# A change to a kernel

A Trainium2 kernel in raw Bass. Each change is traced through the code before it is run; then its result is given, and at the end why.

## The inputs

From the reference program:

~~~python
kernel_name = 'mk_conv_attn_hybrid_d2_conv_nhwc768_r4_8cf580'
~~~

The reference program's inputs, by name, type and shape:

~~~text
x: float32 [4, 16, 16, 192]
L0_conv_in_proj_w: float32 [192, 192]
L0_conv_conv_w: float32 [96, 1, 3, 3]
L0_conv_conv_b: float32 [96]
L0_conv_x_proj_w: float32 [4, 44, 96]
L0_conv_dt_projs_w: float32 [4, 96, 12]
L0_conv_dt_projs_b: float32 [4, 96]
L0_conv_A_logs: float32 [384, 16]
L0_conv_Ds: float32 [384]
L0_conv_out_norm_g: float32 [96]
L0_conv_out_norm_b: float32 [96]
L0_conv_out_proj_w: float32 [192, 96]
L1_attn_w_qkv: float32 [576, 192]
L1_attn_b_qkv: float32 [576]
L1_attn_w_proj: float32 [192, 192]
L1_attn_b_proj: float32 [192]
L1_attn_projection: float32 [64, 16]
L1_ffn_Wq: float32 [192, 192]
L1_ffn_bq: float32 [192]
L1_ffn_Wk: float32 [192, 192]
L1_ffn_bk: float32 [192]
L1_ffn_Wv: float32 [192, 192]
L1_ffn_bv: float32 [192]
L1_ffn_Wr: float32 [192, 12]
L1_ffn_br: float32 [12]
L1_ffn_Wo: float32 [192, 192]
L1_ffn_bo: float32 [192]
L1_ffn_ln_g: float32 [192]
L1_ffn_ln_b: float32 [192]
~~~

## The kernel

This version passes the check below. Parts that the changes do not touch are left out, as marked.

~~~python
from contextlib import ExitStack
import concourse.bass as bass
from concourse import mybir
F32 = mybir.dt.float32
BF16 = mybir.dt.bfloat16
ALU = mybir.AluOpType
ACT = mybir.ActivationFunctionType
AX_X = mybir.AxisListType.X
P = 128
IMAGES, SIDE, CH = 4, 16, 192
L = SIDE * SIDE
HALVES = 2
IMG = IMAGES // HALVES
TOK = IMG * L
TILES = TOK // P
CK = CH // 2
DI, NS, RANK, DIRS = 96, 16, 12, 4
GRP = P // NS
UNITS = DI // GRP
CHUNK = 32
CHUNKS = DI // CHUNK
PER_CHUNK = CHUNK // GRP
XROWS = RANK + 2 * NS
GN_SIZE = CH // 32
HEADS, HD, FEAT, TOPK = 12, 16, 64, 6
HPC = CK // HD
PAIRS = HEADS // 2
KERNEL_EPS = 0.001
RING = 3
SLOTS = 3
STATE_SLOTS = 4
Y_LAG = 3
SOFTPLUS_LINEAR = 40.0
SERIES_BELOW = 0.0025
LAG = 1
PRE_RAW = -3
PRE_CLIP = -2
PRE_EXP = -1
PRE_SERIES = 0
PRE_LN = 0
PRE_MAX = 1
PRE_INP = 2
PRE_HI = (2, 3)
PRE_REST = (4, 5)
PRE_MID = (5, 6)
PRE_LO = (6, 7)
PRE_B = 6
PRE_C = 8
LOG_MAX = 82.0
CONST2 = 3 + 1 + HPC + TOPK
ONES = 7
STAGGER = (1,3)
BESIDE_SECOND = 56
ADD_Y = 3
ACC_ROWS = IMG * (SIDE + 2) - 2
SCANS = HALVES * DIRS
SLOT_COUNT = SCANS * UNITS
FINAL_RING = 8
ATTN_STEPS = (["yT", "yn", "gT", "o", "tn", "tT", "q0", "q1", "q2", "kv00", "kv01", "kv10", "kv11", "cx", "at", "aT",
               "p", "un", "hT", "lg", "cr"])
FFN_STEPS = ["wqk", "wv", "fq", "fk", "fv"] + [f"h{j}" for j in range(TOPK + 2)] + ["cT", "fo", "rn"]
WEIGHT_STEPS = (["w_out", "w_pbd"] + [f"w_qk{i}{rc}{c}" for i in range(2) for rc in range(2) for c in range(2)]
                + ["w_v", "w_proj", "w_f0", "w_f1", "w_f2"])
PE_COST = {"q0": 2.4, "q1": 2.4, "q2": 2.4, "kv00": 2.3, "kv01": 2.3, "kv10": 2.3, "kv11": 2.3, "cx": 3, "at": 3.5, "wqk": 2,
           "wv": 2, "fq": 2.4, "fk": 2.4, "fv": 2, "o": 3, "p": 3, "lg": 4, "h0": 3, "h1": 3.5, "h2": 3.5, "h3": 3.5, "h4": 3.5, "h5": 3.5}
PE_COST_ELSE = 1.5
NO_PRODUCT = {"yn", "tn", "un", "rn", "conv0", "conv1", "silu"}
def staggered(steps, pair, behind):
    return [(steps[i - late], n) for i in range(len(steps) + behind) for n, late in zip(pair, (0, behind))
            if 0 <= i - late < len(steps)]
def side_work():
    beside = [[] for _ in range(SLOT_COUNT)]
    for at, step in ((1, "xh"), (3, "conv0"), (4, "conv1"), (6, "silu"), (8, "z")):
        beside[at].append((step, 1))
    for i, step in enumerate(WEIGHT_STEPS):
        beside[12 + 2 * i].append((step, 0))
    order = staggered(ATTN_STEPS + FFN_STEPS, (0, 1), STAGGER[0])
    first = DIRS * UNITS + 5
    with_costs = [PE_COST.get(step, PE_COST_ELSE) for step, _ in order[:BESIDE_SECOND]]
    done = 0.0
    for u in range(first, SLOT_COUNT):
        while order and done < sum(with_costs) * (u + 1 - first) / (SLOT_COUNT - first) - 1e-6:
            done += PE_COST.get(order[0][0], PE_COST_ELSE)
            beside[u].append(order.pop(0))
    second = staggered(ATTN_STEPS + FFN_STEPS, (2, 3), STAGGER[1])
    attn, second = second[:2 * len(order)], second[2 * len(order):]
    rest = []
    while attn:
        rest += attn[:2] + order[:1]
        attn, order = attn[2:], order[1:]
    rest += order + second
    return beside, rest
def products(step, n):
    if step in NO_PRODUCT:
        return []
    if step in WEIGHT_STEPS:
        return [step]
    if step[0] == "h" and step[1:].isdigit():
        j = int(step[1:])
        return [f"pt{n}{j - 1}"] * (0 < j <= TOPK) + [f"pv{n}{j - 2}"] * (j > 1) + [f"s{n}{j}"] * (j < TOPK)
    return [f"{step}_{n}"]
def preparing(u, at):
    n = (u - at) // UNITS + 1
    if u == 0 and at < 0:
        return 1
    return n if (u - at) % UNITS == 0 and 1 <= n < SCANS and (at >= 0 or n > 1) else None
def ring_plan():
    beside, rest = side_work()
    names = ["w_in", "w_xp", "w_dt", "w_fold", "w_alog", "gm", "gv", "xh_0", "z_0", "d0", "B0", "C0"]
# ... lines 110 to 114 left out
        for part, at in (("B", PRE_B), ("C", PRE_C)):
# ... lines 116 to 120 left out
    plan, held = {}, [0] * FINAL_RING
    for i, name in enumerate(names):
        at = i % RING if i < early else (i - early) % FINAL_RING
# ... lines 124 to 126 left out
def hybrid_kernel(nc, x, in_proj_w, conv_w, conv_b, x_proj_w, dt_w, dt_b, A_logs, Ds, norm_g, norm_b, out_proj_w,
# ... lines 128 to 131 left out
    with ExitStack() as ctx:
        ctx.enter_context(nc.allow_non_contiguous_dma(reason="small parameter vectors"))
        def sb(name, shape, dt=F32):
            return ctx.enter_context(nc.sbuf_tensor(name, shape, dt))
        def shared(name, *tenants):
            def words(shape, dt):
                n = 1
                for d in shape[1:]:
                    n *= d
                return n * (2 if dt == BF16 else 4) // 4
            room = sb(name, [P, max(sum(words(*t) for t in tenant) for tenant in tenants)])
            views = []
            for tenant in tenants:
                at = 0
                for shape, dt in tenant:
                    ap = room[0:shape[0], at:at + words(shape, dt)]
                    at += words(shape, dt)
                    if dt == BF16:
                        ap = ap.bitcast(BF16)
                    dims = "abcde"[:len(shape) - 1]
                    if len(dims) > 1:
                        ap = ap.rearrange(f"p ({' '.join(dims)}) -> p {' '.join(dims)}",
                                          **{d: shape[1 + i] for i, d in enumerate(dims)})
                    views.append(ap)
            return views
        def sem(name):
            return ctx.enter_context(nc.semaphore(name))
        step_bc = [ctx.enter_context(nc.psum_tensor(f"step_bc{i}", [P, TOK], F32)) for i in range(2)]
        inp_bc = [ctx.enter_context(nc.psum_tensor(f"inp_bc{i}", [P, TOK], F32)) for i in range(2)]
        y_acc = ctx.enter_context(nc.psum_tensor("y_acc", [P, TOK], F32))
        banks = [ctx.enter_context(nc.psum_tensor(f"ring{i}", [P, TOK], F32)) for i in range(RING)]
        banks += step_bc + inp_bc + [y_acc]
        def bank(name):
            return banks[ring[name][1]]
        x_tok = sb("x_tok", [P, HALVES * TILES, CH])
        opw = sb("opw", [CK, 2, DI])
        cw = sb("cw", [DI, 9])
        cb = sb("cb", [DI, 2])
        dtb = sb("dtb", [DI, DIRS])
        dsk = sb("dsk", [DI, DIRS])
        gb = sb("gb", [P, 4, CH])
        proj = sb("proj", [FEAT, HD])
        wr = sb("wr", [CK + 1, 2, HEADS])
        wo = sb("wo", [CK, 2, CH])
        ident = sb("ident", [P, P])
        avg6 = sb("avg6", [CK, CK])
        band = sb("band", [P, 2 * DI - GRP])
        spread = sb("spread", [DI, PER_CHUNK, P], BF16)
        dmatch = sb("dmatch", [CK, HD])
        tri = sb("tri", [1, HEADS, HEADS])
        slot_no = sb("slot_no", [CK, TOPK])
        neg_half = sb("neg_half", [P, 8])
        a_log = sb("a_log", [P, DIRS * UNITS])
        a_neg = sb("a_neg", [P, DIRS * UNITS])
        outT = sb("outT", [DI, CH])
        dsum = sb("dsum", [DI, 1])
        qw = sb("qw", [CK + 1, 2, HEADS * FEAT])
        kvw = sb("kvw", [CK + 1, 2, 2, HPC * FEAT + CK])
        pjT = sb("pjT", [CK + 1, 2, CH])
        fT = sb("fT", [CK, 3, 2, CH + 1])
        qkvw, pjw, fw, kp = shared("room_a", [([CK, 6, CH + 1], F32), ([CK, 2, CH + 1], F32), ([CK, 3, 2, CH], F32)],
                                   [([P, TILES, HEADS * FEAT], F32)])
        xnT, irep, prep, pmask, qp, gt, eq, eqt, valr = shared(
            "room_b", [([CK, 2, HALVES * TOK], F32), ([FEAT, HPC, FEAT], F32), ([FEAT, HPC, HD], F32), ([CK, HPC, FEAT], F32)],
            [([P, PAIRS, TOK], F32)], [([1, HEADS, HEADS], F32)] * 3 + [([1, IMG, 3 * HEADS, HD], F32)])
        acc, hn = shared("room_e", [([DI, ACC_ROWS, SIDE], F32)], [([P, TILES, CH], F32)])
        inT, dtT, yn = shared("room_f", [([CK, 2, CH], F32), ([RANK, DIRS, DI], F32)], [([P, TILES, DI], F32)])
        inw, xpw, dtw, alog, ze, tn = shared("room_h", [([DI, 2, CH], F32), ([XROWS, DIRS, DI], F32), ([DI, DIRS, RANK], F32),
                                                        ([DIRS * UNITS, P], F32)], [([P, TILES, DI], F32)],
                                             [([P, TILES, CH], F32)])
        sg, gT = shared("room_i", [([DI, TOK], F32)], [([DI, TOK], F32)])
        prob, probT = ([sb(f"{name}{i}", [P, 2, 2, L]) for i in range(IMG)] for name in ("prob", "probT"))
        fq = [sb("fq0", [P, 2, L])]
        fk = [sb(f"fk{i}", [P, 2, L]) for i in range(IMG)]
        fv, cx = ([sb(f"{name}{i}", [P, 2, CK]) for i in range(IMG)] for name in ("fv", "cx"))
        wsv = [sb(f"wsv{i}", [CK + 1, 2, CK]) for i in range(IMG)]
        wos = [sb(f"wos{i}", [CK + 1, CH]) for i in range(IMG)]
        xpad, wsel1 = shared("room_w", [([DI, IMG, SIDE + 2, SIDE + 2], F32)], [([CK + 1, 2, 2, TOPK * 2 * HD], F32)])
        wsel = [sb("wsel0", [CK + 1, 2, 2, TOPK * 2 * HD]), wsel1]
        pbd, cT0 = shared("room_j", [([CK, HPC * FEAT], F32)], [([CK + 1, L], F32)])
        cT = [cT0, sb("cT1", [CK + 1, L])]
        stack = sb("stack", [DI, 2, CHUNKS, 2 * TOK], BF16)
        b_rep = sb("b_rep", [P, 2, TOK])
        c_rep = sb("c_rep", [P, 2, TOK])
        pre_w = sb("pre_w", [DI, DIRS, DI + 2 * P])
# ... lines 217 to 231 left out
        res = later[:, n:2 * n].rearrange("p (t c) -> p t c", t=TILES)
# ... lines 233 to 250 left out
        tT = sb("tT", [CK + 1, 2, TOK])
# ... lines 252 to 257 left out
        rank = sb("rank", [1, IMG, HEADS])
# ... lines 259 to 267 left out
        S = {n: sem("s_" + n) for n in (
# ... lines 269 to 280 left out
        beside, rest = side_work()
        def fetched(eng, name):
            eng.wait_ge(S["filled"], ring[name][0] + 1)
        def reuse(eng, name):
            _, at, held = ring[name]
            if held:
                eng.wait_ge(free[at], held)
        def taken(eng, name):
            eng.wait_ge(freed(name), ring[name][2] + 1)
        def freed(name):
            return free[ring[name][1]]
        def key_count(n, step):
            return 4 * (n // IMG) + 2 * int(step[2]) + int(step[3]) + 1
        block = ctx.enter_context(nc.Block())
        @block.sync
        def _(sp):
            for h in range(HALVES):
                sp.dma_start(x_tok[:, h * TILES:(h + 1) * TILES, :], x_d[:, h * TILES:(h + 1) * TILES, :]).then_inc(S["x"][h], 16)
            sp.dma_start(inw[:], in_proj_w.rearrange("(o p) c -> p o c", p=DI)).then_inc(S["w_in"], 16)
            sp.dma_start(xpw[:], x_proj_w.rearrange("k r c -> r k c")).then_inc(S["w_xp"], 16)
            sp.dma_start(dtw[:], dt_w.rearrange("k c r -> c k r")).then_inc(S["w_xp"], 16)
            sp.dma_start(alog[:], A_logs.rearrange("(g c) n -> g (c n)", c=GRP)).then_inc(S["w_alog"], 16)
            sp.dma_start(cw[:], conv_w.rearrange("c a y x -> c (a y x)")).then_inc(S["w_small"], 16)
            sp.dma_start(cb[:, 0:1], conv_b.rearrange("(c a) -> c a", a=1)).then_inc(S["w_small"], 16)
            sp.dma_start(dtb[:], dt_b.rearrange("k c -> c k")).then_inc(S["w_small"], 16)
            sp.dma_start(dsk[:], Ds.rearrange("(k c) -> c k", c=DI)).then_inc(S["w_small"], 16)
            sp.dma_start(opw[:], out_proj_w.rearrange("(o p) c -> p o c", p=CK)).then_inc(S["w_in"], 16)
            for i, v in enumerate((norm_g, norm_b)):
                sp.dma_start(gb[:, i, 0:DI], v.rearrange("(a c) -> a c", a=1).to_broadcast([P, DI])).then_inc(S["w_gb"], 16)
            for i, v in enumerate((ln_g, ln_b)):
                sp.dma_start(gb[:, 2 + i, :], v.rearrange("(a c) -> a c", a=1).to_broadcast([P, CH])).then_inc(S["w_gb"], 16)
            sp.dma_start(qkvw[:, :, 0:CH], w_qkv.rearrange("(o p) c -> p o c", p=CK)).then_inc(S["w_qkv"], 16)
            sp.dma_start(qkvw[:, :, CH], b_qkv.rearrange("(o p) -> p o", p=CK)).then_inc(S["w_qkv"], 16)
            sp.dma_start(proj[:], projection).then_inc(S["w_qkv"], 16)
            sp.dma_start(pjw[:, :, 0:CH], w_proj.rearrange("(o p) c -> p o c", p=CK)).then_inc(S["w_proj"], 16)
            sp.dma_start(pjw[:, :, CH], b_proj.rearrange("(o p) -> p o", p=CK)).then_inc(S["w_proj"], 16)
            for i, (w, b) in enumerate(((Wq, bq), (Wk, bk), (Wv, bv))):
                sp.dma_start(fw[:, i, :, :], w.rearrange("(o p) c -> p o c", p=CK)).then_inc(S["w_ffn"], 16)
                sp.dma_start(fT[:, i, :, CH], b.rearrange("(o p) -> p o", p=CK)).then_inc(S["w_ffn"], 16)
            sp.dma_start(wr[0:CK, :, :], Wr.rearrange("(o p) c -> p o c", p=CK)).then_inc(S["w_wo"], 16)
            sp.dma_start(wr[CK:CK + 1, 1, :], br.rearrange("(a c) -> a c", a=1)).then_inc(S["w_wo"], 16)
            sp.dma_start(wo[:], Wo.rearrange("(o p) c -> p o c", p=CK)).then_inc(S["w_wo"], 16)
            for i in range(IMG):
                sp.dma_start(wos[i][CK:CK + 1, :], bo.rearrange("(a c) -> a c", a=1)).then_inc(S["w_bo"], 16)
            for n in range(SCANS):
                if n >= 2:
                    sp.wait_ge(S["bc_inp"], UNITS * (n - 1))
                for part, (src, s) in enumerate(((hi, "hi"), (mid, "mid"), (lo, "lo"))):
                    sp.wait_ge(S[s], 2 * (n + 1))
                    for j in range(CHUNKS):
                        sp.dma_start(stack[CHUNK * part:CHUNK * (part + 1), n % 2, j, :],
                                     src[CHUNK * j:CHUNK * (j + 1), :, :]).then_inc(S["stack"], 16)
            for n in range(IMAGES):
                h, b = n // IMG, n % IMG
                sp.wait_ge(S["fin"], n + 1)
                sp.dma_start(out_d[:, 2 * n:2 * n + 2, :], res[:, 2 * b:2 * b + 2, :]).then_inc(S["outd"][b], 16)
            for b in range(IMG):
                sp.wait_ge(S["outd"][b], 16 * HALVES)
        @block.gpsimd
        def _(pool):
            g = nc.gpsimd
            g.memset(ident[:], 0.0).then_inc(S["zeroed"], 1)
            g.memset(avg6[:], 1.0 / GN_SIZE).then_inc(S["zeroed"], 1)
            g.memset(pmask[:], 1.0).then_inc(S["zeroed"], 1)
            g.memset(band[:], 1.0).then_inc(S["zeroed"], 1)
            g.memset(spread[:], 0.0).then_inc(S["zeroed"], 1)
            g.memset(dmatch[:], 0.0).then_inc(S["zeroed"], 1)
            g.memset(tri[:], 1.0).then_inc(S["zeroed"], 1)
            pool.wait_ge(S["zeroed"], 7)
            g.affine_select(out=ident[:], in_=ident[:], pattern=[[-1, P]], compare_op=ALU.not_equal, fill=1.0,
# ... lines 351 to 368 left out
            g.memset(xpad[:], 0.0).then_inc(S["const"], 1)
            def inv_sqrt(dst, src, ready, count, done):
                pool.wait_ge(S[ready], count)
                g.tensor_tensor(dst, src, neg_half[0:dst.shape[0], 0:dst.shape[1]], ALU.pow).then_inc(S[done], 1)
            pool.wait_ge(S["const"], 8)
# ... lines 374 to 388 left out
            def orders(h):
                pool.wait_ge(S["xs0"], IMG * (h + 1))
                grid = xs[:, h, 0, :].rearrange("p (b y x) -> p b x y", b=IMG, x=SIDE)
                rows = xs[:, h, 0, :].rearrange("p (b l) -> p b l", b=IMG)
                for b in range(IMG):
                    g.tensor_copy(xs[:, h, 1, b * L:(b + 1) * L].rearrange("p (x y) -> p x y", x=SIDE),
                                  grid[:, b, :, :]).then_inc(S["xs"], 1)
                g.tensor_copy(xs[:, h, 2, :].rearrange("p (b l) -> p b l", b=IMG), rows[:, :, ::-1]).then_inc(S["xs"], 1)
                for b in range(IMG):
                    g.tensor_copy(xs[:, h, 3, b * L:(b + 1) * L].rearrange("p (x y) -> p x y", x=SIDE),
                                  grid[:, b, ::-1, ::-1]).then_inc(S["xs"], 1)
            def series(n):
                pool.wait_ge(S["sp_exp"], n + 1)
                if n > 0:
                    pool.wait_ge(S["sp_max"], n)
                g.tensor_scalar(sps[:], spe[:], -0.5, 1.0, ALU.mult, ALU.add).then_inc(S["sp_t"], 1)
                pool.wait_ge(S["sp_t"], n + 1)
                g.tensor_tensor(sps[:], sps[:], spe[:], ALU.mult).then_inc(S["sp_s"], 1)
            def left_of_mid(n, i):
                pool.wait_ge(S["mid"], 2 * n + i + 1)
                g.tensor_tensor(lo[:, i, :], step2[:, i, :], mid[:, i, :], ALU.subtract).then_inc(S["lo"], 1)
            def weigh(u):
                n, g12 = u // UNITS, u % UNITS
                if g12 == 0:
                    taken(pool, f"C{n}")
                pool.wait_ge(S["state"], u + 1)
                if u >= SLOTS:
                    pool.wait_ge(S["y_mm"], u - SLOTS + 1)
                g.tensor_tensor(outp[:, u % SLOTS, :], state[:, u % STATE_SLOTS, :], c_rep[:, n % 2, :],
                                ALU.mult).then_inc(S["outp"], 1)
            def side(step, n):
                h, b = n // IMG, n % IMG
# ... lines 421 to 426 left out
                if step == "yn":
                    pool.wait_ge(S["norm_y"], 3 * (n + 1))
                    g.tensor_tensor(yn[:, ts, :], yn[:, ts, :], z[:, h, ts, :], ALU.mult).then_inc(S["gate"], 1)
                if step == "cr":
                    taken(pool, f"cr_{n}")
                    if n >= IMG:
                        pool.wait_ge(S["sel"], 4 * (n - 1))
                    for i in range(2):
                        for u, w in ((0, 1), (1, 2)):
                            g.tensor_scalar(hot[:, u, i, b, :], slot_no[:], col[:, 0, i, b:b + 1], col[:, w, i, b:b + 1],
                                            ALU.is_equal, ALU.mult).then_inc(S["hot"], 1)
                    pool.wait_ge(S["hot"], 4 * (n + 1))
                    if n >= IMG:
                        fetched(pool, f"wv_{n - IMG}")
                    for i in range(2):
                        g.tensor_tensor(sel_m[:, b, i, :, :], dmatch[:].unsqueeze(1).to_broadcast([CK, TOPK, HD]),
                                        hot[:, 0, i, b, :].unsqueeze(2).to_broadcast([CK, TOPK, HD]), ALU.mult).then_inc(S["sel"], 1)
                        g.tensor_tensor(sel_u[:, b, i, :, :], dmatch[:].unsqueeze(1).to_broadcast([CK, TOPK, HD]),
                                        hot[:, 1, i, b, :].unsqueeze(2).to_broadcast([CK, TOPK, HD]), ALU.mult).then_inc(S["sel"], 1)
                if step == "rn":
                    pool.wait_ge(S["norm_r"], 4 * (n + 1))
                    g.tensor_tensor(res[:, ts, :], res[:, ts, :], x_tok[:, 2 * n:2 * n + 2, :], ALU.add).then_inc(S["fin"], 1)
            orders(0)
            series(0)
# ... lines 451 to 468 left out
        def _(act):
            a = nc.scalar
            def evac(name, *copies):
                fetched(act, name)
                for dst, src in copies:
                    ins = a.copy(dst, src)
                ins.then_inc(freed(name), 1)
# ... lines 476 to 486 left out
            def group_normed(h):
                for c in range(2):
                    for b in range(IMG):
                        s = c * IMAGES + h * IMG + b
                        a.activation(xnT[:, c, h * TOK + b * L:h * TOK + (b + 1) * L],
                                     gn_banks[2 * h + c][0:CK, b * L:(b + 1) * L],
                                     ACT.Identity, bias=gbi[:, s:s + 1], scale=grs[:, s:s + 1]).then_inc(S["xn"], 1)
# ... lines 494 to 541 left out
            def pre_raw(n):
                fetched(act, f"d{n}")
                if n > 0:
                    act.wait_ge(S["lo"], 2 * n)
                a.activation(step2[:, 0, :], bank(f"d{n}")[0:DI, :], ACT.Identity,
                             bias=dtb[:, n % DIRS:n % DIRS + 1]).then_inc(freed(f"d{n}"), 1)
            def pre_softplus(n):
                act.wait_ge(S["sp_in"], n + 1)
                if n > 0:
                    act.wait_ge(S["sp_s"], n)
                a.activation(spe[:], spl[:], ACT.Exp).then_inc(S["sp_exp"], 1)
                act.wait_ge(S["sp_exp"], n + 1)
                a.activation(spl[:], spe[:], ACT.Ln, bias=1.0).then_inc(S["sp_ln"], 1)
            def pre_bc(n, which):
                name, dst, gone = (f"B{n}", b_rep, "drive") if which == "B" else (f"C{n}", c_rep, "outp")
                fetched(act, name)
                if n >= 2:
                    act.wait_ge(S[gone], UNITS * (n - 1))
                a.copy(dst[:, n % 2, :], bank(name)[:, :]).then_inc(freed(name), 1)
            def pre_hi(n, i):
                act.wait_ge(S["step"] if i else S["sp_max"], n + 1)
                if n > 0:
                    act.wait_ge(S["stack"], 16 * 9 * n)
                a.copy(hi[:, i, :], step2[:, i, :]).then_inc(S["hi"], 1)
            def pre_mid(n, i):
                act.wait_ge(S["rest"], 2 * n + i + 1)
                a.copy(mid[:, i, :], step2[:, i, :]).then_inc(S["mid"], 1)
            def expo(u):
                act.wait_ge(S["bc_step"], u + 1)
                if u >= SLOTS:
                    act.wait_ge(S["state"], u - SLOTS + 1)
                at = u % (DIRS * UNITS)
                a.activation(decay[:, u % SLOTS, :, 1:L],
                             step_bc[u % 2][:, :].rearrange("p (b l) -> p b l", b=IMG)[:, :, 1:L],
                             ACT.Exp, scale=a_neg[:, at:at + 1]).then_inc(S["decay"], 1)
            def turned_probs(n, j):
                p, m = n % IMG, n // IMG * TOPK + j
                if m >= 2:
                    fetched(act, f"pv{n - IMG * (j < 2)}{(j - 2) % TOPK}")
                name = f"pt{n}{j}"
                evac(name, (probT[p][:, m % 2, :, :].rearrange("p a b -> p (a b)"), bank(name)[:, :]))
            def exp_scores(n, j):
                p, m = n % IMG, n // IMG * TOPK + j
                name = f"s{n}{j}"
                act.wait_ge(S["prob_bias"][p], m + 1)
                if m >= 2:
                    fetched(act, f"pt{n - IMG * (j < 2)}{(j - 2) % TOPK}")
                    act.wait_ge(S["prob_rec"][p], m - 1)
                for q in range(2):
                    a.activation(prob[p][:, m % 2, q, :], bank(name)[:, q * L:(q + 1) * L], ACT.Exp,
                                 bias=nmaxs[p][:, m % 2, q:q + 1], scale=HD ** -0.5,
                                 accum_out=psum_row[p][:, m % 2, q:q + 1]).then_inc(S["prob"][p] if q == 0 else freed(name), 1)
# ... lines 594 to 682 left out
        def _(dve):
            v = nc.vector
            v.memset(decay[:], 0.0).then_inc(S["ones"], 1)
            v.memset(tT[CK:CK + 1, :, :], 1.0).then_inc(S["ones"], 1)
            for i in range(IMG):
                v.memset(cT[i][CK:CK + 1, :], 1.0).then_inc(S["ones"], 1)
# ... lines 689 to 691 left out
            for i in range(4):
                h, c = i // 2, i % 2
                dve.wait_ge(S["gn_turned"], i + 1)
                for b in range(IMG):
                    v.bn_stats(gst[:, c * IMAGES + h * IMG + b, :], gn_banks[i][0:CK, b * L:(b + 1) * L]).then_inc(S["gn_stats"], 1)
            dve.wait_ge(S["gn_stats"], 8)
            for s in range(8):
                v.bn_aggr(gmv[:, s, :], gst[:, s, :]).then_inc(S["gn_stats"], 1)
            fetched(dve, "w_alog")
            v.tensor_scalar(a_log[:], bank("w_alog")[:, 0:DIRS * UNITS], LOG_MAX, None, ALU.min).then_inc(freed("w_alog"), 1)
            fetched(dve, "gm")
            dve.wait_ge(S["gn_stats"], 16)
# ... lines 704 to 706 left out
            dve.wait_ge(S["gn_dev"], 1)
            v.tensor_tensor(gsq[:], gdv[:], gdv[:], ALU.mult).then_inc(S["gn_dev"], 1)
            dve.wait_ge(S["gn_dev"], 2)
            v.tensor_tensor(gva[:], gsq[:], gmv[:, :, 1], ALU.add).then_inc(S["gn_var"], 1)
            fetched(dve, "gv")
            v.tensor_scalar(gve[:], bank("gv")[0:CK, 0:8], 1e-5, None, ALU.add).then_inc(freed("gv"), 1)
            taken(dve, "gv")
            v.tensor_scalar(gmean[:], gmean[:], -1.0, None, ALU.mult).then_inc(S["gn_eps"], 1)
            dve.wait_ge(S["gn_rsqrt"], 1)
            v.tensor_tensor(gbi[:], gmean[:], grs[:], ALU.mult).then_inc(S["gn_bias"], 1)
            dve.wait_ge(S["w_small"], 64)
            v.reduce_sum(dsum[:], dsk[:], AX_X).then_inc(S["small"], 1)
            def front(step, h):
                if step in ("conv0", "conv1"):
                    for i in (range(5) if step == "conv0" else range(5, 9)):
                        window = xpad[:].rearrange("p b y x -> p (b y) x")[:, i // 3:i // 3 + ACC_ROWS, i % 3:i % 3 + SIDE]
                        sums = acc[:]
                        if i == 0:
                            taken(dve, f"xh_{h}")
                            if h:
                                dve.wait_ge(S["xs0"], IMG * h)
                            v.tensor_scalar(sums, window, cw[:, 0:1], cb[:, 0:1], ALU.mult, ALU.add).then_inc(S["conv"], 1)
                        else:
                            dve.wait_ge(S["conv"], 9 * h + i)
                            v.scalar_tensor_tensor(sums, window, cw[:, i:i + 1], sums, ALU.mult, ALU.add).then_inc(S["conv"], 1)
                if step == "silu":
                    dve.wait_ge(S["conv"], 9 * (h + 1))
                    dve.wait_ge(S["conv_e"], 4 * (h + 1))
                    for b in range(IMG):
                        img = slice(b * L, (b + 1) * L)
                        v.tensor_tensor(xs[:, h, 0, img], conv_out[b], sg[:, img], ALU.mult).then_inc(S["xs0"], 1)
                    v.memset(wsel[h][:], 0.0).then_inc(S["wsel_zero"], 1)
                if step == "z":
                    dve.wait_ge(S["z_kept"], h + 1)
                    dve.wait_ge(S["gate_e"], 2 * (h + 1))
                    v.tensor_tensor(z[:, h, :, :], z[:, h, :, :], ze[:], ALU.mult).then_inc(S["gate_s"], 1)
            def weights(step):
                if step == "w_out":
                    dve.wait_ge(S["w_qkv"], 48)
                    dve.wait_ge(S["ident"], 1)
                    v.tensor_copy(prep[:], proj[:].unsqueeze(1).to_broadcast([FEAT, HPC, HD])).then_inc(S["repl"], 1)
                    v.tensor_copy(irep[:], ident[0:FEAT, 0:FEAT].unsqueeze(1).to_broadcast([FEAT, HPC, FEAT])).then_inc(S["repl"], 1)
                if step == "w_pbd":
                    fetched(dve, "w_pbd")
                    dve.wait_ge(S["const"], 8)
                    v.scalar_tensor_tensor(pbd[:], bank("w_pbd")[0:CK, 0:HPC * FEAT], float(HD) ** -0.25,
                                           pmask[:].rearrange("p a b -> p (a b)"), ALU.mult, ALU.mult).then_inc(freed("w_pbd"), 1)
            front("conv0", 0)
            front("conv1", 0)
            dve.wait_ge(S["a_exp"], 1)
            v.tensor_scalar(a_neg[:], a_neg[:], -1.0, None, ALU.mult).then_inc(S["neg_a"], 1)
            front("silu", 0)
            def pre_clip(n):
                taken(dve, f"d{n}")
                v.tensor_scalar(spl[:], step2[:, 0, :], SOFTPLUS_LINEAR, None, ALU.min).then_inc(S["sp_in"], 1)
            def pre_ln(n):
                dve.wait_ge(S["sp_ln"], n + 1)
                v.scalar_tensor_tensor(spl[:], spe[:], SERIES_BELOW, spl[:], ALU.is_ge, ALU.mult).then_inc(S["sp_l"], 1)
            def pre_max(n):
                dve.wait_ge(S["sp_l"], 2 * n + 1)
                v.tensor_tensor(step2[:, 0, :], step2[:, 0, :], spl[:], ALU.max).then_inc(S["sp_l"], 1)
                dve.wait_ge(S["sp_l"], 2 * n + 2)
                dve.wait_ge(S["sp_s"], n + 1)
                v.tensor_tensor(step2[:, 0, :], step2[:, 0, :], sps[:], ALU.max).then_inc(S["sp_max"], 1)
            def pre_inp(n):
                h, k = n // DIRS, n % DIRS
                dve.wait_ge(S["sp_max"], n + 1)
                if k > 0:
                    dve.wait_ge(S["xs"], 5 * (h + 1))
                v.tensor_tensor(step2[:, 1, :], step2[:, 0, :], xs[:, h, k, :], ALU.mult).then_inc(S["step"], 1)
            def left_of_hi(n, i):
                dve.wait_ge(S["hi"], 2 * n + i + 1)
                v.tensor_tensor(step2[:, i, :], step2[:, i, :], hi[:, i, :], ALU.subtract).then_inc(S["rest"], 1)
            def drive_of(u):
                n = u // UNITS
                if u % UNITS == 0:
                    taken(dve, f"B{n}")
                if u >= STATE_SLOTS:
                    dve.wait_ge(S["outp"], u - STATE_SLOTS + 1)
                dve.wait_ge(S["bc_inp"], u + 1)
                v.tensor_tensor(drive[:, u % STATE_SLOTS, :], b_rep[:, n % 2, :], inp_bc[u % 2][:, :],
                                ALU.mult).then_inc(S["drive"], 1)
            def scan(u):
                dve.wait_ge(S["drive"], u + 1)
                dve.wait_ge(S["decay"], u + 1)
                v.tensor_tensor_scan(state[:, u % STATE_SLOTS, :], decay[:, u % SLOTS, :, :].rearrange("p b l -> p (b l)"),
                                     drive[:, u % STATE_SLOTS, :], 0.0, ALU.mult, ALU.add).then_inc(S["state"], 1)
            def add_y(n):
                h, k = n // DIRS, n % DIRS
                dve.wait_ge(S["y_mm"], UNITS * (n + 1))
                rows = y_sum[:].rearrange("p (b l) -> p b l", b=IMG)
                turned = y_sum[:].rearrange("p (b y x) -> p b x y", b=IMG, x=SIDE)
                if n > 0:
                    dve.wait_ge(S["y_ev"], n)
                if k == 0:
# ... lines 802 to 804 left out
                    v.scalar_tensor_tensor(y_sum[:], xs[:, h, 0, :], dsum[:, 0:1], y_acc[0:DI, :],
                                           ALU.mult, ALU.add).then_inc(S["y_ev"], 1)
                elif k == 2:
                    v.tensor_tensor(rows, rows, y_acc[0:DI, :].rearrange("p (b l) -> p b l", b=IMG)[:, :, ::-1],
                                    ALU.add).then_inc(S["y_ev"], 1)
                else:
                    for b in range(IMG):
                        src = y_acc[0:DI, b * L:(b + 1) * L].rearrange("p (x y) -> p x y", x=SIDE)
                        if k == 3:
                            src = src[:, ::-1, ::-1]
                        v.tensor_tensor(turned[:, b, :, :], turned[:, b, :, :], src, ALU.add).then_inc(S["y_ev" if b else "y_part"], 1)
            def statistics(n, i, src_of, tag, eps):
                b = n % IMG
                for t in range(2):
                    v.bn_stats(mst[:, i, 2 * b + t, :], src_of(t)).then_inc(S["stat_" + tag], 1)
                dve.wait_ge(S["stat_" + tag], 2 * (n + 1))
                for t in range(2):
                    v.bn_aggr(mv[:, i, 2 * b + t, :], mst[:, i, 2 * b + t, :]).then_inc(S["agg_" + tag], 1)
                dve.wait_ge(S["agg_" + tag], 2 * (n + 1))
                v.tensor_scalar(mv[:, i, 2 * b:2 * b + 2, 1], mv[:, i, 2 * b:2 * b + 2, 1], eps, None, ALU.add).then_inc(S["eps_" + tag], 1)
            def normed(n, i, dst, src_of, tag):
                b = n % IMG
                dve.wait_ge(S["rsqrt_" + tag], n + 1)
                for t in range(2):
                    v.tensor_scalar(dst[:, 2 * b + t, :], src_of(t), mv[:, i, 2 * b + t, 0:1], rs[:, i, 2 * b + t:2 * b + t + 1],
                                    ALU.subtract, ALU.mult).then_inc(S["norm_" + tag], 1)
            def normed_affine(n, i, dst, src_of, tag, gain, bias, product=None):
                b = n % IMG
                dve.wait_ge(S["rsqrt_" + tag], n + 1)
                dve.wait_ge(S["w_gb"], 64)
                each = 3 if product else 4
                for t in range(2):
                    v.scalar_tensor_tensor(dst[:, 2 * b + t, :], src_of(t), mv[:, i, 2 * b + t, 0:1], gain, ALU.subtract,
                                           ALU.mult).then_inc(freed(product) if product and t == 1 else S["norm_" + tag], 1)
                dve.wait_ge(S["norm_" + tag], each * n + each - 2)
                if product:
                    taken(dve, product)
                for t in range(2):
                    v.scalar_tensor_tensor(dst[:, 2 * b + t, :], dst[:, 2 * b + t, :], rs[:, i, 2 * b + t:2 * b + t + 1], bias,
                                           ALU.mult, ALU.add).then_inc(S["norm_" + tag], 1)
            def residual(dst, src, name):
                fetched(dve, name)
                v.tensor_tensor(dst, src, bank(name)[:, 0:2 * CH].rearrange("p (t c) -> p t c", t=2), ALU.add).then_inc(freed(name), 1)
                taken(dve, name)
            def route(n):
                b = n % IMG
                name = f"lg_{n}"
                fetched(dve, name)
                lg_, val_, rank_, msum_ = lg[:, b, :], val[:, b, :, :], rank[:, b, :], msum[:, b, :]
                v.tensor_scalar(lg_, bank(name)[0:1, 0:HEADS], 1.0 / L, None, ALU.mult).then_inc(freed(name), 1)
                taken(dve, name)
                li = lg_.unsqueeze(2).to_broadcast([1, HEADS, HEADS])
                lj = lg_.unsqueeze(1).to_broadcast([1, HEADS, HEADS])
                v.tensor_tensor(eq[:], lj, li, ALU.is_equal).then_inc(S["logit_eq"], 1)
                v.tensor_tensor(gt[:], lj, li, ALU.is_gt).then_inc(S["rank"], 1)
                dve.wait_ge(S["logit_eq"], n + 1)
                v.tensor_tensor(eqt[:], eq[:], tri[:], ALU.mult).then_inc(S["rank"], 1)
                dve.wait_ge(S["rank"], 5 * n + 2)
                v.tensor_tensor(eq[:], gt[:], eqt[:], ALU.add).then_inc(S["rank"], 1)
                dve.wait_ge(S["rank"], 5 * n + 3)
                v.reduce_sum(rank_, eq[:], AX_X).then_inc(S["rank"], 1)
                dve.wait_ge(S["rank"], 5 * n + 4)
                v.tensor_scalar(val_[:, 2, :], rank_, float(TOPK), None, ALU.is_lt).then_inc(S["rank"], 1)
                dve.wait_ge(S["rank"], 5 * n + 5)
                v.tensor_tensor(gt[:], tri[:], val_[:, 2, :].unsqueeze(1).to_broadcast([1, HEADS, HEADS]), ALU.mult).then_inc(S["slot_of"], 1)
                v.tensor_tensor(msum_, val_[:, 2, :], lg_, ALU.add).then_inc(S["slot_of"], 1)
                dve.wait_ge(S["slot_of"], 2 * (n + 1))
                v.reduce_sum(val_[:, 0, :], gt[:], AX_X).then_inc(S["vals"], 1)
                v.tensor_tensor(val_[:, 1, :], msum_, lg_, ALU.subtract).then_inc(S["vals"], 1)
                dve.wait_ge(S["vals"], 2 * (n + 1))
                v.tensor_copy(valr[:, b, :, :], val_.rearrange("p a b -> p (a b)").unsqueeze(2).to_broadcast([1, 3 * HEADS, HD])).then_inc(S["val_rows"], 1)
            def row_max(n, j):
                p, m = n % IMG, n // IMG * TOPK + j
                name = f"s{n}{j}"
                fetched(dve, name)
                v.tensor_reduce(nmax[p][:, m % 2, :], bank(name)[:, :].rearrange("p (q k) -> p q k", q=2), AX_X, ALU.max).then_inc(S["prob_max"][p], 1)
                dve.wait_ge(S["prob_max"][p], m + 1)
                if m >= 2:
                    dve.wait_ge(S["prob"][p], m - 1)
                v.tensor_scalar(nmaxs[p][:, m % 2, :], nmax[p][:, m % 2, :], -(HD ** -0.5), None, ALU.mult).then_inc(S["prob_bias"][p], 1)
            def sum_reciprocal(n, j):
                p, m = n % IMG, n // IMG * TOPK + j
                taken(dve, f"s{n}{j}")
                v.reciprocal(prec[p][:, m % 2, :], psum_row[p][:, m % 2, :]).then_inc(S["prob_rec"][p], 1)
            def weighted(n, j):
                p, m = n % IMG, n // IMG * TOPK + j
                name = f"pv{n}{j}"
                fetched(dve, name)
                dve.wait_ge(S["prob_rec"][p], m + 1)
                v.tensor_tensor(cx[p][:, :, j * HD:(j + 1) * HD], bank(name)[:, 0:2 * HD].rearrange("p (q d) -> p q d", q=2),
                                prec[p][:, m % 2, :].unsqueeze(2).to_broadcast([P, 2, HD]), ALU.mult).then_inc(freed(name), 1)
            def side(step, n):
                h, b = n // IMG, n % IMG
                p = b
                name = f"{step}_{n}"
                ts = slice(2 * b, 2 * b + 2)
                tk = x_tok[:, 2 * n:2 * n + 2, :]
                if step in WEIGHT_STEPS:
                    weights(step)
                elif step in ("conv0", "conv1", "z", "silu"):
                    front(step, n)
                elif step == "yT":
                    fetched(dve, name)
                    statistics(n, 0, lambda t: bank(name)[:, t * DI:(t + 1) * DI], "y", 1e-5)
                elif step == "yn":
                    src = f"yT_{n}"
                    normed_affine(n, 0, yn, lambda t: bank(src)[:, t * DI:(t + 1) * DI], "y", gb[:, 0, 0:DI], gb[:, 1, 0:DI], src)
                elif step == "o":
                    residual(tk, tk, name)
                    statistics(n, 1, lambda t: tk[:, t, :], "t", 1e-5)
                elif step == "tn":
                    normed(n, 1, tn, lambda t: tk[:, t, :], "t")
                elif step[0] == "q":
                    fetched(dve, name)
                    i = 2 * int(step[1])
                    v.tensor_scalar(qp[:, i:i + 2, b * L:(b + 1) * L], bank(name)[:, :].rearrange("p (i l) -> p i l", i=2),
                                    KERNEL_EPS, KERNEL_EPS, ALU.add, ALU.max).then_inc(freed(name), 1)
                elif step[:2] == "kv":
                    t, j, w = 2 * b + int(step[2]), int(step[3]), HPC * FEAT
                    fetched(dve, name)
                    v.tensor_scalar(kp[:, t, j * w:(j + 1) * w], bank(name)[:, 0:w], KERNEL_EPS, KERNEL_EPS,
                                    ALU.add, ALU.max).then_inc(S["key"][b], 1)
                elif step == "at":
                    fetched(dve, name)
                    src = bank(name)[:, 0:2 * HEADS * (HD + 1)].rearrange("p (t h d) -> p t h d", t=2, h=HEADS)
                    v.reciprocal(arec[:, ts, :].unsqueeze(3), src[:, :, :, HD:HD + 1]).then_inc(S["a_rec"], 1)
                    dve.wait_ge(S["a_rec"], n + 1)
                    for t in range(2):
                        v.tensor_tensor(ao[:, 2 * b + t, :].rearrange("p (h d) -> p h d", d=HD), src[:, t, :, 0:HD],
                                        arec[:, 2 * b + t, :].unsqueeze(2).to_broadcast([P, HEADS, HD]),
                                        ALU.mult).then_inc(S["att"] if t == 0 else freed(name), 1)
                elif step == "p":
                    residual(tk, tk, name)
# ... lines 938 to 943 left out
                    fetched(dve, name)
                    if n >= IMG:
                        dve.wait_ge(S["hot"], 4 * (n - 1))
                    v.tensor_copy(col[:, :, :, b], bank(name)[0:CK, 0:6].rearrange("p (u i) -> p u i", u=3)).then_inc(freed(name), 1)
                elif step[0] == "h" and step != "hT":
                    j = int(step[1:])
                    if 0 < j <= TOPK:
                        sum_reciprocal(n, j - 1)
                    if j > 1:
                        weighted(n, j - 2)
                    if j < TOPK:
                        row_max(n, j)
                elif step == "fo":
                    if h:
                        dve.wait_ge(S["outd"][b], 16 * h)
                    residual(res[:, ts, :], hn[:, ts, :], name)
                    statistics(n, 3, lambda t: res[:, 2 * b + t, :], "r", 1e-12)
                elif step == "rn":
                    normed_affine(n, 3, res, lambda t: res[:, 2 * b + t, :], "r", gb[:, 2, :], gb[:, 3, :])
            pre_clip(0)
            pre_ln(0)
            pre_max(0)
            pre_inp(0)
            left_of_hi(0, 0)
            left_of_hi(0, 1)
            front("z", 0)
            for u in range(SLOT_COUNT):
                if u % UNITS == ADD_Y and u > UNITS:
                    add_y(u // UNITS - 1)
                drive_of(u)
                if u > 0:
                    scan(u - 1)
                for at, part in ((PRE_CLIP, pre_clip), (PRE_LN, pre_ln), (PRE_MAX, pre_max), (PRE_INP, pre_inp)):
                    if preparing(u, at):
                        part(preparing(u, at))
                for i in range(2):
                    if preparing(u, PRE_REST[i]):
# ... lines 981 to 990 left out
        def _(pe):
            t_ = nc.tensor
            idn = ident[:]
            def begin(name):
                reuse(pe, name)
                return bank(name)
            def done(ins):
                ins.then_inc(S["filled"], 1)
# ... lines 999 to 1079 left out
            def pre(n, parts="dBC"):
                h, k = n // DIRS, n % DIRS
                if k == 0:
                    pe.wait_ge(S["xs0"], IMG * (h + 1))
                else:
                    pe.wait_ge(S["xs"], 5 * (h + 1))
                for part in parts:
                    at, m = {"d": (0, DI), "B": (DI, P), "C": (DI + P, P)}[part]
                    b_ = begin(f"{part}{n}")
                    done(t_.matmul(b_[0:m, :], pre_w[:, k, at:at + m], xs[:, h, k, :], start=True, stop=True))
# ... lines 1090 to 1102 left out
            def sum_states(u):
                n, g12 = u // UNITS, u % UNITS
                pe.wait_ge(S["outp"], u + 1)
                if g12 == 0 and n > 0:
                    pe.wait_ge(S["y_ev"], n)
                at = DI - GRP - GRP * g12
                t_.matmul(y_acc[0:DI, :], band[:, at:at + DI], outp[:, u % SLOTS, :],
                          start=(g12 == 0), stop=(g12 == UNITS - 1)).then_inc(S["y_mm"], 1)
            def scores(n, j):
                p = n % IMG
                b_ = begin(f"s{n}{j}")
                r0, ch = 2 * HD * (j % 4), j // 4
                for q in range(2):
                    ins = t_.matmul(b_[:, q * L:(q + 1) * L], fq[p][r0:r0 + HD, ch, q * P:(q + 1) * P], fk[p][r0:r0 + HD, ch, :],
                                    start=True, stop=True)
                done(ins)
            def turn_probs(n, j):
                p, m = n % IMG, n // IMG * TOPK + j
                b_ = begin(f"pt{n}{j}")
                taken(pe, f"s{n}{j}")
                for kt in range(2):
                    for q in range(2):
                        ins = t_.transpose(b_[:, (2 * kt + q) * P:(2 * kt + q + 1) * P], prob[p][:, m % 2, q, kt * P:(kt + 1) * P], idn)
                done(ins)
            def weigh_values(n, j):
                p, m = n % IMG, n // IMG * TOPK + j
                b_ = begin(f"pv{n}{j}")
                taken(pe, f"pt{n}{j}")
                for q in range(2):
                    for kt in range(2):
                        ins = t_.matmul(b_[:, q * HD:(q + 1) * HD], probT[p][:, m % 2, kt, q * P:(q + 1) * P],
                                        fv[p][:, kt, j * HD:(j + 1) * HD], start=(kt == 0), stop=(kt == 1))
                done(ins)
            def turn(b_, src, b):
                for c in range(2):
                    for t in range(2):
                        ins = t_.transpose(b_[0:CK, c * L + t * P:c * L + (t + 1) * P], src[:, 2 * b + t, c * CK:(c + 1) * CK], idn)
                done(ins)
            def side(step, n):
# ... lines 1142 to 1162 left out
                if step == "yT":
                    pe.wait_ge(S["y_ev"], DIRS * (h + 1))
                    for t in range(2):
                        ins = t_.transpose(b_[:, t * DI:(t + 1) * DI], y_sum[:, at0 + t * P:at0 + (t + 1) * P], ident[0:DI, 0:DI])
# ... lines 1167 to 1309 left out
_INS = ["x"] + ["L0_conv_" + n for n in ("in_proj_w", "conv_w", "conv_b", "x_proj_w", "dt_projs_w", "dt_projs_b", "A_logs",
# ... lines 1311 to 1313 left out
_OUTS = [((4, 16, 16, 192), "float32")]
def kernel(**inputs):
# ... lines 1316 to 1321 left out
    for name in _INS:
        a = _np.ascontiguousarray(inputs[name])
        arrays[f"in_{name}_dram"] = a
        args.append(nc.dram_tensor(f"in_{name}_dram", a.shape, _mybir.dt.from_np(a.dtype), kind="ExternalInput").ap())
    for i, (shape, dtype) in enumerate(_OUTS):
        dt = _mybir.dt.from_np(_np.dtype(dtype))
        args.append(nc.dram_tensor(f"out_{i}_dram", shape, dt, kind="ExternalOutput").ap())
# ... lines 1329 to 1333 left out
~~~

## The check

Each version is built for the chip and then run in the instruction-level simulator with its race detector on. The run must end, and the outputs must be finite and agree with the reference within bounds. A version can fail by a data race, a semaphore race, a deadlock, NaN or inf, wrong values, a read of memory that it has not written, or a refusal by the build. The simulator fills memory that was never written with NaN and refuses most reads of bytes that still belong to an earlier tile.

## Change 1, to the kernel above

~~~diff
--- before.py
+++ after.py
@@ -49,8 +49,9 @@
 LOG_MAX = 82.0
 CONST2 = 3 + 1 + HPC + TOPK
 ONES = 7
-STAGGER = (1,3)
-BESIDE_SECOND = 56
+MIX = 1
+STAGGER = 3
+FIRST_STEP = 4
 ADD_Y = 3
 ACC_ROWS = IMG * (SIDE + 2) - 2
 SCANS = HALVES * DIRS
@@ -64,6 +65,9 @@
 PE_COST = {"q0": 2.4, "q1": 2.4, "q2": 2.4, "kv00": 2.3, "kv01": 2.3, "kv10": 2.3, "kv11": 2.3, "cx": 3, "at": 3.5, "wqk": 2,
            "wv": 2, "fq": 2.4, "fk": 2.4, "fv": 2, "o": 3, "p": 3, "lg": 4, "h0": 3, "h1": 3.5, "h2": 3.5, "h3": 3.5, "h4": 3.5, "h5": 3.5}
 PE_COST_ELSE = 1.5
+PE_ROOM = 4.0
+UNITS_AFTER = {step: 1 for step in ("q0", "q1", "q2", "kv00", "kv01", "kv10", "wqk", "wv", "fq", "fk")} | {"cr": 3}
+UNITS_AFTER_ELSE = 2
 NO_PRODUCT = {"yn", "tn", "un", "rn", "conv0", "conv1", "silu"}
 def staggered(steps, pair, behind):
     return [(steps[i - late], n) for i in range(len(steps) + behind) for n, late in zip(pair, (0, behind))
@@ -74,20 +78,29 @@
         beside[at].append((step, 1))
     for i, step in enumerate(WEIGHT_STEPS):
         beside[12 + 2 * i].append((step, 0))
-    order = staggered(ATTN_STEPS + FFN_STEPS, (0, 1), STAGGER[0])
-    first = DIRS * UNITS + 5
-    with_costs = [PE_COST.get(step, PE_COST_ELSE) for step, _ in order[:BESIDE_SECOND]]
-    done = 0.0
-    for u in range(first, SLOT_COUNT):
-        while order and done < sum(with_costs) * (u + 1 - first) / (SLOT_COUNT - first) - 1e-6:
-            done += PE_COST.get(order[0][0], PE_COST_ELSE)
-            beside[u].append(order.pop(0))
-    second = staggered(ATTN_STEPS + FFN_STEPS, (2, 3), STAGGER[1])
-    attn, second = second[:2 * len(order)], second[2 * len(order):]
+    steps = ATTN_STEPS + FFN_STEPS
+    done, ready = [0, 0], [DIRS * UNITS + FIRST_STEP, DIRS * UNITS + FIRST_STEP + 1]
+    order = []
+    for u in range(DIRS * UNITS, SLOT_COUNT):
+        held = 0.0
+        for n in (0, 1):
+            if ready[n] > u or done[n] >= (len(steps) if n == 0 else done[0]):
+                continue
+            step = steps[done[n]]
+            if held and held + PE_COST.get(step, PE_COST_ELSE) > PE_ROOM:
+                continue
+            held += PE_COST.get(step, PE_COST_ELSE)
+            beside[u].append((step, n))
+            done[n] += 1
+            ready[n] = u + UNITS_AFTER.get(step, UNITS_AFTER_ELSE)
+    for i in range(min(done), len(steps)):
+        order += [(steps[i], n) for n in (0, 1) if i >= done[n]]
+    second = staggered(ATTN_STEPS + FFN_STEPS, (2, 3), STAGGER)
+    attn, second = second[:MIX * len(order)], second[MIX * len(order):]
     rest = []
     while attn:
-        rest += attn[:2] + order[:1]
-        attn, order = attn[2:], order[1:]
+        rest += attn[:MIX] + order[:1]
+        attn, order = attn[MIX:], order[1:]
     rest += order + second
     return beside, rest
 def products(step, n):
~~~

### Trace

1. Hunks, in order.
 - Constants: `STAGGER` becomes the integer 3, `BESIDE_SECOND` goes, and `MIX = 1` and `FIRST_STEP = 4` arrive. Schedule only.
 - `PE_ROOM`, `UNITS_AFTER` and `UNITS_AFTER_ELSE` are new: a per-unit PE budget and a gap after each step.
 - `side_work`: images 0 and 1 are placed separately into `beside[u]`, the leftovers go to `order`, and images 2 and 3 are mixed in one to one. No tensor, semaphore or shape is edited. The issue order of the attention and FFN steps changes, and with it the order in which `room_a`, `room_b`, the ring banks and the counting semaphores are used.

2. Removed names: `STAGGER[0]`, `STAGGER[1]` and `BESIDE_SECOND` were read only in the replaced lines among those printed. `staggered(..., STAGGER)` now gets an integer, as `behind` needs. There are 21 attention steps and 5 + 8 + 3 = 16 FFN steps, 37 in all. This closes.

3. Image 0 by hand. UNITS = 96 / 8 = 12, DIRS*UNITS = 48, SLOT_COUNT = 96. `ready[0]` = 52. `held` is 0 when n = 0 is tried, so image 0 is never refused:
 - yT 52, yn 54, gT 56, o 58, tn 60, tT 62
 - q0 64, q1 65, q2 66, kv00 67, kv01 68, kv10 69, kv11 70
 - cx 72, at 74, aT 76, p 78, un 80, hT 82, lg 84, cr 86
 - wqk 89, wv 90, fq 91, fk 92, fv 93, h0 95.
 So `done[0]` = 27.

4. Image 1 by hand. `ready[1]` = 53, and it may be refused by `held + PE_COST > PE_ROOM`.
 - yT 53, yn 55, gT 57, o 59, tn 61, tT 63. q0 is ready at 65.
 - At 65 to 70 image 0 holds 2.4 or 2.3, and 2.4 more exceeds 4.0, so q0 is refused six times. It goes at 71.
 - At 72 cx_0 (3) refuses q1, which goes at 73. At 74 at_0 refuses q2, which goes at 75.
 - kv00 goes at 76 (1.5 + 2.3 = 3.8) and kv01 at 77. At 78 p_0 refuses kv10, which goes at 79. kv11 goes at 80 (3.8).
 - cx is ready at 82, where hT_0 1.5 + 3 = 4.5 refuses it. It goes at 83. at goes at 85, aT at 87.
 - p is ready at 89 and refused through 93 (2 + 3, or 2.4 + 3). It goes at 94.
 So `done[1]` = 17. At unit 84 image 0 is at index 19 (lg) while image 1 has not yet reached index 14 (at).

5. Do the semaphores counted by n still see image 0 first? `done[n] >= done[0]` refuses image 1 whenever it would pass image 0, and n = 0 is tried first in a unit. Thus `5 * n + 2` on `rank`, `n + 1` on `a_rec` and `4 * (n + 1)` on `hot` still count image 0 before image 1. In the leftover loop the pair order is (0, 1) at each i, and i starts at 17. This closes for the visible counts.

6. Does the lag break a shared buffer? `room_b` has three tenants:
 - `xnT, irep, prep, pmask`;
 - `qp`, `[P, PAIRS, TOK]` in F32;
 - `gt, eq, eqt` (`[1, 12, 12]` each) with `valr` (`[1, 2, 36, 16]`).
 Every tenant starts at word 0. On partition 0, `gt` takes words 0..143, `eq` 144..287, `eqt` 288..431, and `valr` for b = 0 takes 432..1007. `qp` pair 0 takes words 0..511, of which image 1 (`b * L:(b + 1) * L`) owns 256..511. Pair 1 of image 1 is 768..1023. So route(0) writes words 256..511 and 768..1007 on partition 0, inside image 1's queries.

7. When is `qp` live for image 1? The DVE writes it at q0, q1 and q2 (units 71, 73, 75) with `v.tensor_scalar(qp[:, i:i + 2, b * L:(b + 1) * L], ...)`. Its PE reader is in an omitted part of PE `side`. The DVE side of `at` divides numerators by a denominator from `src[:, :, :, HD:HD + 1]`, which is queries times the context made in `cx`, so the queries are consumed by the `at` product. at_1 stands at unit 85. lg_0 is at unit 84, where the DVE runs `v.tensor_tensor(eq[:], lj, li, ALU.is_equal)`, then `eqt` and `valr`.

8. How did the older order avoid this? With `STAGGER[0]` = 1, lg_0 (index 19) was issued beside index 18 of image 1, four steps past at_1. With the second pair's stagger of 3, lg_2 stands beside index 16, again past 14. The room relied on a lag of fewer than five steps, and the new lag exceeds that.

9. Does any wait order PE at_1 against DVE route(0)? `route` waits only `fetched(dve, "lg_0")` and its own counters. `filled` at lg_0 covers PE products issued before it, cx_1 at 83 included, but at_1 is issued afterwards. In the other direction, visible PE waits near unit 85 are on `outp`, `y_ev` and ring reuse. `outp` follows `state` from scans of earlier units, which the DVE issues before unit 84's side step. Ring reuse for at_1, the product after lg_0 apart from scan preparation, asks for an older tenant of one of three banks, not for the end of `route`. A wait in the omitted PE code cannot be quoted. If one did order at_1 after route(0), the queries would already be overwritten by 0/1 flags and the values would be wrong. An order the other way needs a DVE wait that covers at_1, in `route` or ahead of it, and none is printed in `route`.

10. Correct values are therefore excluded, given that `at` reads `qp`. Engines synchronise only through semaphores, by the Trainium skill's architecture overview, and unsynchronised access to the same memory is a hazard. The `eq`, `eqt` and `valr` writes against the PE read of `qp` are such a pair.

11. Remaining places. The leftovers are 10 steps of image 0 and 20 of image 1, 30 in all, beginning un_1, hT_1, lg_1. Mixed one to one with images 2 and 3, lg_1 is third, while q0_2 is index 6 of its own image and comes later, so `room_b` is not hit there. `gt` and `eq` between route(0) and route(1) close on `dve.wait_ge(S["vals"], 2 * (n + 1))`. `kp` over `qkvw` and `fw` in `room_a`: weight steps end at unit 12 + 2*14 = 40, before kv00_0 at 67. `ring_plan` is partly left out, so ring order is not judged.

12. Weighing. The one fault found is `room_b`: lg_0 overwrites `qp` of image 1 while at_1 is still to read it, with no printed wait between DVE and PE. The race detector should report it before values are compared. Wrong values is the fallback if an unseen wait orders the pair. The forecast is a data race.

Verdict before the run: it fails with a data race (chance of passing: 5 in 100).

### Result

The version failed with a data race.

~~~text
RaceCondition: Single-core race (core 0)
WRITE(room_b) without proper synchronization with prior op READ(room_b) which is PE instruction #478, but this WRITE is only synchronized with PE instructions through #474.
Prior Instruction I-4057 :  PE Matmult wait:S[s_free2]>=26 out=[dt.float32@ring1_set:[[512, 128], [1, 34]]] in=[dt.float32@cbd_set+204:[[408, 128], [1, 34]], dt.float32@room_b_set+256:[[3072, 128], [1, 128]]] start_tensor_calc=True stop_tensor_calc=True tile_size=(128, 128) tile_position=(0, 0) 
Current Instruction I-2544 : DVE TensorTensor wait:S[s_free0]>=27 out=[dt.float32@room_b_set+144:[[3072, 1], [1, 144]]] in=[dt.float32@lg_set:[[24, 1], [0, 12], [1, 12]], dt.float32@lg_set:[[24, 1], [1, 12], [0, 12]]] op=AluOpType.is_equal  update:S[s_logit_eq]++1
~~~

## Trying a fix

Steps 6 to 9 found this: PE #478 reads `qp` of image 1 from `room_b` word 256 for at_1, while the `is_equal` of `route(0)` writes `eq` into words 144 to 287, synchronized only through PE #474. The repair tried here places at_1 before lg_0.

~~~diff
--- before.py
+++ after.py
@@ -88,4 +88,6 @@
                 continue
             step = steps[done[n]]
+            if n == 0 and step == "lg" and done[1] <= steps.index("at"):
+                continue
             if held and held + PE_COST.get(step, PE_COST_ELSE) > PE_ROOM:
                 continue
~~~

at_1 stays at unit 85 and lg_0 moves from 84 to 86, so `fetched` for lg_0 counts at_1's product first. Then `done` ends at 26 and 19. The 29 leftovers begin lg_1, cr_1, both before q0_2, and fo_0 precedes un_2. No space, wait or count is added. The risk is another lag-sensitive buffer or ring order in the omitted lines that this race hid; a pass is more likely than not. Chance of passing: 77 in 100.

The patched version passed the check.

The run confirms that placing at_1 before lg_0 lets `fetched` cover the read; the patched version was not run on a chip. It cures the fault by placement and adds no wait. It gives up lg_0 at unit 84, and h0_0 leaves unit 95 for the leftovers. The gate covers images 0 and 1 alone: for images 2 and 3 a `STAGGER` of 5 would put lg_2 before at_3, so it belongs there too.

## Why change 1 failed

The deciding rule is in the code. The `shared` helper starts every tenant of a room at word 0, so once image 1's queries stand in `qp`, `route(0)` is safe only where it is ordered after their last read. Before the change the lag of 1 issued lg_0 after at_1, and `fetched` for lg_0 covered that read.

A chip could be harmed too. The Trainium skill's architecture overview says engines synchronise only through semaphores and calls unsynced access to the same memory a real hazard. `eq` could replace queries before at_1 reads them (not run).

The trace in hindsight. Steps 6 to 9 decided it, and they hold: the word overlap, the units of lg_0 and at_1, and the missing wait.

Step 7 inferred from the DVE side that `at` reads `qp`. Step 9 relied on omitted PE waits and on where the DVE places its side steps. The first result settles both for this pair. Step 10 goes too far in saying that correct values are excluded: without an order the read may still come first, as it did in the reported run, where the read is the prior operation. The pass of the patched version, which moves steps and edits no buffer or wait, bears out step 8's account of the lag.

To carry over. When a change reorders steps of several images over buffers that share bytes, compare every tenant's first write with the other image's last read of the old tenant. Confirm that the writer's wait covers the read, for example by counting the read itself or, where the PE is the reader, a product issued after that read.
